# Rebalancing the counting steps between ScalarE and VectorE, spreading the zero-fill DMAs of the aggregate scratch over the edge loop, and moving the node-phase hand-over point

A Trainium2 kernel in raw Bass, reviewed for correctness before it was run.

## The reference

~~~python
import numpy as np
import jax
import jax.numpy as jnp
def _softmax(x, axis=-1):
    return jax.nn.softmax(x, axis=axis)
def _gelu(x):
    return jax.nn.gelu(x, approximate=True)
def _silu(x):
    return jax.nn.silu(x)
def _sigmoid(x):
    return jax.nn.sigmoid(x)
def _layernorm(x, axis=-1, eps=1e-05):
    m = jnp.mean(x, axis=axis, keepdims=True)
    v = jnp.var(x, axis=axis, keepdims=True)
    return (x - m) / jnp.sqrt(v + eps)
def _scatter_add(tgt, idx, src, axis=0):
    return tgt.at[idx].add(src)
def _segment_sum(src, seg, n):
    return jax.ops.segment_sum(src, seg, n)
kernel_name = 'mk_gnn_resnorm_d1_gnn_r64_a62aba'
def setup_inputs(seed: int=0):
    np.random.seed(seed)
    _w = jnp.asarray
    def _rec_inputs():
        import jax
        import jax.numpy as jnp
        _gk = jax.random.key(seed)
        x = -0.0003713 + 1 * jax.random.normal(jax.random.fold_in(_gk, 1), (100000, 128), jnp.float32)
        src = jax.random.randint(jax.random.fold_in(_gk, 2), (50000,), 0, 100000, jnp.int32)
        dst = jnp.minimum((100000 * jax.random.uniform(jax.random.fold_in(_gk, 3), (50000,)) ** 2.0).astype(jnp.int32), 99999)
        _o = jnp.argsort(dst, stable=True)
        src = src[_o]
        dst = dst[_o]
        edge_attr_64 = 0.000155561 + 1.00019 * jax.random.normal(jax.random.fold_in(_gk, 11), (50000, 64), jnp.float32)
        return (x, src, dst, edge_attr_64)
    x, src, dst, edge_attr_64 = _rec_inputs()
    def _L0_gnn_setup():
        import jax, jax.numpy as jnp
        import numpy as np
        N, E, D, ED = (100000, 9375, 128, 64)
        RMS_EPS = 1.1920929e-07
        DEG_POWER = 0.5
        key = jax.random.key(seed)
        ks = jax.random.split(key, 12)
        s = 0.05
        return {'x': jax.random.normal(ks[0], (N, D), jnp.float32), 'edge_index': jax.random.randint(ks[1], (2, E), 0, N, jnp.int32), 'edge_attr': jax.random.normal(ks[2], (E, ED), jnp.float32), 'W1n': jax.random.normal(ks[3], (D, D), jnp.float32) * s, 'b1n': jnp.zeros((D,), jnp.float32), 'W2n': jax.random.normal(ks[4], (D, D), jnp.float32) * s, 'b2n': jnp.zeros((D,), jnp.float32), 'W1e': jax.random.normal(ks[5], (ED, D), jnp.float32) * s, 'b1e': jnp.zeros((D,), jnp.float32), 'W2e': jax.random.normal(ks[6], (D, D), jnp.float32) * s, 'b2e': jnp.zeros((D,), jnp.float32), 'gin_eps': jnp.float32(0.0), 'rms_w': jnp.ones((D,), jnp.float32)}
    _L0_gnn_all = _L0_gnn_setup()
    _L0_gnn_in = {k: v for k, v in _L0_gnn_all.items() if k in ('W1n', 'b1n', 'W2n', 'b2n', 'W1e', 'b1e', 'W2e', 'b2e', 'gin_eps', 'rms_w')}
    del _L0_gnn_all
    return {'x': x, 'src': src, 'dst': dst, 'edge_attr_64': edge_attr_64, 'L0_gnn_W1n': _L0_gnn_in['W1n'], 'L0_gnn_b1n': _L0_gnn_in['b1n'], 'L0_gnn_W2n': _L0_gnn_in['W2n'], 'L0_gnn_b2n': _L0_gnn_in['b2n'], 'L0_gnn_W1e': _L0_gnn_in['W1e'], 'L0_gnn_b1e': _L0_gnn_in['b1e'], 'L0_gnn_W2e': _L0_gnn_in['W2e'], 'L0_gnn_b2e': _L0_gnn_in['b2e'], 'L0_gnn_gin_eps': _L0_gnn_in['gin_eps'], 'L0_gnn_rms_w': _L0_gnn_in['rms_w']}
def reference(x, src, dst, edge_attr_64, L0_gnn_W1n, L0_gnn_b1n, L0_gnn_W2n, L0_gnn_b2n, L0_gnn_W1e, L0_gnn_b1e, L0_gnn_W2e, L0_gnn_b2e, L0_gnn_gin_eps, L0_gnn_rms_w):
    import jax
    import jax.numpy as jnp
    def _L0_gnn_ref(x, edge_index, edge_attr, W1n, b1n, W2n, b2n, W1e, b1e, W2e, b2e, gin_eps, rms_w):
        import jax, jax.numpy as jnp
        import numpy as np
        N, E, D, ED = (100000, 9375, 128, 64)
        RMS_EPS = 1.1920929e-07
        DEG_POWER = 0.5
        src, dst = (edge_index[0], edge_index[1])
        n = x.shape[0]
        deg = jnp.maximum(jnp.zeros((n,), x.dtype).at[dst].add(1.0), 1.0)
        edge_weight = (deg[src] * deg[dst]) ** (-DEG_POWER)
        edge_msg = jax.nn.relu(edge_attr @ W1e + b1e) @ W2e + b2e
        messages = (x[src] + edge_msg) * edge_weight[:, None]
        agg = jax.ops.segment_sum(messages, dst, num_segments=n)
        combined = (1.0 + gin_eps) * x + agg
        h = jax.nn.relu(combined @ W1n + b1n) @ W2n + b2n
        out = h + x
        out = out * jax.lax.rsqrt(jnp.mean(out * out, axis=-1, keepdims=True) + RMS_EPS) * rms_w
        return out
    edge_index = jnp.stack([src, dst])
    x = _layernorm(x + _L0_gnn_ref(x, edge_index, edge_attr_64, L0_gnn_W1n, L0_gnn_b1n, L0_gnn_W2n, L0_gnn_b2n, L0_gnn_W1e, L0_gnn_b1e, L0_gnn_W2e, L0_gnn_b2e, L0_gnn_gin_eps, L0_gnn_rms_w), axis=-1)
    return x
_drawn_inputs = setup_inputs
def setup_inputs(seed=0):
    import zlib
    import numpy as np
    out = dict(_drawn_inputs(seed))
    spreads = {'L0_gnn_b1n': (0.0, 0.413),
     'L0_gnn_b2n': (0.0, 0.1),
     'L0_gnn_b1e': (0.0, 2.0),
     'L0_gnn_b2e': (0.0, 2.0),
     'L0_gnn_rms_w': (1.0, 0.2)}
    factors = {'edge_attr_64': 6.833, 'L0_gnn_W1e': 6.826, 'L0_gnn_W2e': 5.415}
    for name, (base, spread) in spreads.items():
        noise = np.random.default_rng([zlib.crc32(name.encode()), seed]).standard_normal(out[name].shape)
        drawn = base * np.exp(spread * noise) if base else spread * noise
        out[name] = jnp.asarray(drawn.astype(out[name].dtype))
    for name, factor in factors.items():
        out[name] = (out[name] * factor).astype(out[name].dtype)
    return out
~~~

## The kernel before

This version passed the check below.

Parts that the change does not touch are left out, as marked.

~~~python
import concourse.bass as bass
from concourse import mybir
from contextlib import ExitStack
class Count:
    def __init__(self, i, per, base, first=1, last=2):
        self.i, self.per, self.base, self.first, self.last = i, per, base, first, last
    def __add__(self, k):
        return Count(self.i, self.per, self.base + k, self.first, self.last)
    def __sub__(self, k):
        return Count(self.i, self.per, self.base - k, self.first, self.last)
    def __mul__(self, k):
        return Count(self.i, self.per * k, self.base * k, self.first, self.last)
    def __floordiv__(self, k):
        assert self.per % k == 0
        return Count(self.i, self.per // k, self.base // k, self.first, self.last)
    def below(self, limit):
        lo, hi = self.per * self.first + self.base, self.per * (self.last - 1) + self.base
        assert hi < limit or lo >= limit
        return hi < limit
    def value(self):
        return self.i * self.per + self.base if self.base >= 0 else self.i * self.per - -self.base
def build(nc, x, src, dst, edge_attr, W1n, b1n, W2n, b2n, W1e, b1e, W2e, b2e, gin_eps, rms_w, out):
# ... lines 23 to 26 left out
    ALU = mybir.AluOpType
    ACT = mybir.ActivationFunctionType
    P = 128
    N, D = x.shape
    E, ED = edge_attr.shape
    RMS_EPS = 1.1920929e-07
    EPS_FLOOR = 1e-12
    LN_EPS = 1e-05
    TB = 4
    W = TB * P
    EQUAL = 7
    T = -(-E // (P * EQUAL * 2 * TB)) * EQUAL * 2 * TB
    TG = T // EQUAL
    TF = TG // 2
    SEG = P * TG
    G = EQUAL + 1
    TILES = [TF, TF] + [TG] * (G - 2)
    FIRST = [sum(TILES[:s]) for s in range(G)]
    ENDS = [sum(TILES[:s + 1]) for s in range(G)]
    START = [P * (T - ENDS[s]) for s in range(G)]
    BATCHES = T // TB
    END_BATCH = [n // TB for n in ENDS]
    PAIRS = BATCHES // 2
    REST = E - START[0]
    FULL_P, LAST_T = REST // TF, REST % TF
    assert 0 < FULL_P < P and 0 < LAST_T and TF % TB == 0 and BATCHES % 2 == 0
    NO_NODE = 2 * N
    XS = 34
    ER = 4
    SUMP = 4
    SPILL_LAG = 7
    ACT_SPILLS = 2
    CHUNK = 14
    STAGES = 3
    CHUNKS = T // CHUNK
    assert TF % CHUNK == 0 and T % CHUNK == 0
    DR = 4
    JOIN_STEP = 5
    JOIN_AT = 2
    ROWS = FULL_P // 32 * 32
    SKIP = 1000000.0
    BIG = 65536.0
    LOW = 2 * P
    HIGH = -(-N // LOW)
    HIGH += HIGH % 2
    CS = 4
    KEYS_AT, KEYS_TURN_AT, LISTS_AT, TURN_AT, JOINS_AT, OPS = 1, 3, 8, 40, 46, 2
    CHUNK_BITS = 2
    KCH = 1 << CHUNK_BITS
    KEYS = KCH * P
    HIGHS = -(-N // KEYS)
    DIGIT = 2048
    CANDS = -(-E // DIGIT)
    COLS = HIGHS + CANDS
    assert COLS <= W // 2 and 2 * HIGH <= HIGHS * KCH and HIGH <= W and DIGIT * CANDS < 65504
    assert E < 65504 and (N + P) * 2 < 2 ** 24
    NPP = N // P
    NREM = N - NPP * P
    BN = 16
    SPB = BN // TB
    BROWS = BN * P
    BLOCKS = -(-N // BROWS)
    LASTC = (N - (BLOCKS - 1) * BROWS) // P
    assert 0 < LASTC < BN and NREM
    STEPS = SPB * BLOCKS
    XR, AR = 4, 4
    RR, ZR = 4, 16
    OUT_LAG = 6
    OR = 4
    SPLIT = BLOCKS - 4
    PAIRED = (BLOCKS - 4) // 2 * 2
    MIX_ALONE, END_ALONE = 136, 120
    EARLY, EARLY_FROM, EARLY_EVERY = 0, 392, 1
    assert EARLY_FROM + EARLY * EARLY_EVERY <= T and EARLY <= TG + JOIN_AT
    assert MIX_ALONE <= SPLIT * SPB and END_ALONE <= SPLIT * SPB
    agg_d = nc.dram_tensor("agg_scratch", (N + P, D), f32)
    agg_rows = agg_d[:, :]
    key_d = nc.dram_tensor("src_key_scratch", (T * P,), f16)
    spill_d = nc.dram_tensor("sums_scratch", (P, T, D), f32)
    with ExitStack() as ctx:
        def sb(name, shape, dt=f32):
            return ctx.enter_context(nc.sbuf_tensor(name, shape, dt))
        def sem(name):
            return ctx.enter_context(nc.semaphore(name))
        def sems(name, n):
            return [sem(f"{name}{i}") for i in range(n)]
        ident = sb("ident", [P, P])
        iota_i = sb("iota_i", [P, HIGH], i32)
        iota_h = sb("iota_h", [P, HIGH], f16)
        key_i = sb("key_i", [P, KCH], i32)
        key_no = sb("key_no", [P, KCH])
        iota_x = sb("iota_x", [P, COLS], f16)
        ones_b = sb("ones_b", [P, P], bf16)
        w1e = sb("w1e", [2 * ED, D])
        w2e = sb("w2e", [D, D])
        w1n = sb("w1n", [D, D])
        w2n = sb("w2n", [D, D])
# ... lines 124 to 141 left out
        def sb(name, shape, dt=f32):
            return counting.enter_context(nc.sbuf_tensor(name, shape, dt))
# ... lines 144 to 149 left out
        def sb(name, shape, dt=f32):
            return listing.enter_context(nc.sbuf_tensor(name, shape, dt))
# ... lines 152 to 154 left out
        def sb(name, shape, dt=f32):
            return ctx.enter_context(nc.sbuf_tensor(name, shape, dt))
        staged = sb("staged", [P, STAGES, CHUNK, D])
        persistent, early = ctx, ctx.enter_context(ExitStack())
        def sb(name, shape, dt=f32):
            return early.enter_context(nc.sbuf_tensor(name, shape, dt))
        xs = sb("xs", [P, XS, TB, D])
        zeros = sb("zeros", [P, BN, D])
        dst_x = sb("dst_x", [P, T + 2 * G], i32)
        dst_hi = sb("dst_hi", [P, T])
# ... lines 165 to 192 left out
        digits = sb("digits", [P, KCH, COLS], f16)
        ea = sb("ea", [P, ER, 2 * TB, ED])
        highq = sb("highq", [P, ER, 2 * W], f16)
        eaT = sb("eaT", [2 * ED, 2, W // 2])
        stepping = early.enter_context(ExitStack())
        def sb(name, shape, dt=f32):
            return stepping.enter_context(nc.sbuf_tensor(name, shape, dt))
        steps = sb("steps", [P, CS, TB, LOW], f16)
        stepping.close()
        def sb(name, shape, dt=f32):
            return early.enter_context(nc.sbuf_tensor(name, shape, dt))
        picks = sb("picks", [P, 2, KCH, W], f16)
        summing = early.enter_context(ExitStack())
        def sb(name, shape, dt=f32):
            return summing.enter_context(nc.sbuf_tensor(name, shape, dt))
# ... lines 208 to 225 left out
        def sb(name, shape, dt=f32):
            return early.enter_context(nc.sbuf_tensor(name, shape, dt))
# ... lines 228 to 233 left out
        def sb(name, shape, dt=f32):
            return persistent.enter_context(nc.sbuf_tensor(name, shape, dt))
        xn = sb("xn", [P, XR, BN, D])
        ag = sb("ag", [P, AR, BN, D])
        cT = sb("cT", [P, 2, W])
        hn = sb("hn", [P, 2, W])
        res = sb("res", [P, RR, TB, D])
        squares = sb("squares", [P, TB, D])
        xsc = sb("xsc", [P, 2, TB, D])
        on = sb("on", [P, OR, BN, D])
        z = sb("z", [P, ZR, TB, D])
        ssq = sb("ssq", [P, 4, BN])
        rms = sb("rms", [P, 4, TB])
        stats = sb("stats", [P, 4, BN, 6])
        mean2 = sb("mean2", [P, 2, BN])
        apart2 = sb("apart2", [P, 2, BN])
        within = sb("within", [P, 2, BN])
        between = sb("between", [P, 2, BN])
        total = sb("total", [P, 2, BN])
        variance = sb("variance", [P, 2, BN])
        spread = sb("spread", [P, 2, BN])
        neg_mean = sb("neg_mean", [P, 4, BN])
        offset = sb("offset", [P, 4, BN])
        rstd = sb("rstd", [P, 4, BN])
        ps = [ctx.enter_context(nc.psum_tensor(f"bank{i}", [P, 512], f32)) for i in range(8)]
        src_padded = sem("src_padded")
# ... lines 260 to 270 left out
        zero_set = sem("zero_set")
        agg_zeroed = sems("agg_zeroed", 2)
        dchain = sem("dchain")
        bias_ready = sem("bias_ready")
# ... lines 275 to 282 left out
        high_hot = sem("high_hot")
        steps_ready = sem("steps_ready")
        counted = sem("counted")
        cnt_ready = sem("cnt_ready")
# ... lines 287 to 294 left out
        lists_ready = sem("lists_ready")
        ea_in = sems("ea_in", ER)
        xs_in = sems("xs_in", XS)
        highq_in = sems("highq_in", ER)
        picks_ready = sem("picks_ready")
        last_squared = sem("last_squared")
# ... lines 301 to 373 left out
        def run_nodes(eng, step, tail, alone_too=True):
            unroll = SPB * XR
            rounds = PAIRED * SPB // unroll
            first = min(MIX_ALONE + 6, END_ALONE + 18) // unroll
            then = -(-max(MIX_ALONE + 8, END_ALONE + 22) // unroll)
            def written(lo, hi):
                for n in range(lo, hi):
# ... lines 381 to 395 left out
        def mixed_alone(m):
            return below(m, MIX_ALONE)
        def ended_alone(m):
            return below(m, END_ALONE)
        def paired(n, u, lag):
            K = (n - lag) // (2 * SPB)
            return u % (2 * SPB) == lag % (2 * SPB) and (not isinstance(K, int) or 0 <= K < PAIRED // 2)
        def pair_slots(u, lag):
            return (u - lag) // (2 * SPB) % 2 * 2
        def single(k):
            return isinstance(k, int) and PAIRED <= k < BLOCKS and not late(k)
        def act_share(w):
            return TB - 2 if w % SPB == SPB - 1 else TB - 1
        def late(B):
            return isinstance(B, int) and B >= BLOCKS - 2
        def scaled_steps(n, u, lag, near):
            if not isinstance(n, int) or n < STEPS + 4:
                return [(n - lag, u - lag)] if live(n - lag, STEPS) else []
            def reached(i):
                return min(STEPS + 4 - lag + 2 * (i - STEPS - 4), i - near)
            return [(m, m) for m in range(reached(n), min(reached(n + 1), STEPS))]
        def block_loads(B, ring):
            return (B // ring + 1 + (isinstance(B, int) and B == BLOCKS - 1)) * 16
        def ag_landed(B, slot):
            return block_loads(B, AR) - 16 * (slot == 0)
        def place(n, u):
            return n // SPB, (u // SPB) % XR, (u // SPB) % AR, (u % SPB) * TB
        ZERO_FIRST, ZERO_THEN = 8, 20
        ZERO_AHEAD = len(agg_zeroed)
        ZERO_TILES = -(-NPP // BN)
        ZERO_DMAS = ZERO_TILES + 2
        WEIGHTS = 9
        COUNTS = (0, 1, 6)
        def count_bank(b, j):
            return ps[COUNTS[(2 * b + j // 2) % 3]][:, j % 2 * (W // 2):j % 2 * (W // 2) + COLS]
        DST_DMAS = G + 2
        def runs(tile, more=0):
            two = 2 * (TF + more)
            return [tile[:, 0:two].rearrange("p (g t) -> p g t", t=TF + more),
                    tile[:, two:T + more * G].rearrange("p (g t) -> p g t", t=TG + more)]
        GROUPS_OF = (slice(0, 2), slice(2, G))
        def groups_by(b):
            return sum(e <= b for e in END_BATCH)
        def pieces(q):
            lo, hi = q * 2 * TB, (q + 1) * 2 * TB
            return [(s, max(lo, FIRST[s]), min(hi, ENDS[s])) for s in range(G) if max(lo, FIRST[s]) < min(hi, ENDS[s])]
        ROW_BANKS = ((2, 3), (4, 5), (6, 7))
        def h_bank(f):
            return ps[7 if f else 3][:, 0:W // 2]
        def last_rows(s, lo, hi):
            return max(0, min(hi, LAST_T) - lo) if s == 0 else 0
        def ea_dmas(q):
            return sum(1 if s else 3 if last_rows(s, lo, hi) else 2 for s, lo, hi in pieces(q))
        def ea_loaded(b):
            q = b // 2
            return 16 * sum(ea_dmas(k) for k in range(q % ER, q + 1, ER))
        ag_zero = agg_d[0:NPP * P, :].rearrange("(p i) d -> p i d", p=P)
        def block_rows(t, B):
            lo, w = (N - BROWS * (B + 1), BN) if B < BLOCKS - 1 else (NREM, LASTC)
            return t[lo:lo + w * P, :].rearrange("(p i) d -> p i d", p=P)
        def store_step(eng, B, o, k):
            c, w = k * TB, min(TB, LASTC - k * TB)
            eng.wait_ge(fin_dve, SPB + k + 1)
            eng.wait_ge(fin_last, B * SPB + min(k + 1, SPB - 1))
            eng.dma_start(block_rows(out, B)[:, c:c + w, :], on[:, o, c:c + w, :]).then_inc(out_sent[o], 16)
        @block.sync
        def _(sp):
# ... lines 463 to 473 left out
            sp.wait_ge(dst_in, DST_DMAS * 16)
            def zero(first, last):
                for k in range(first, min(last, ZERO_TILES)):
                    c, w = k * BN, min(BN, NPP - k * BN)
                    need(sp, agg_zeroed[k % ZERO_AHEAD], 16 * (k // ZERO_AHEAD))
                    sp.dma_start(ag_zero[:, c:c + w, :], zeros[:, 0:w, :]).then_inc(agg_zeroed[k % ZERO_AHEAD], 16)
            zero(0, 2)
            for o, i in ((w1e[0:ED, :], W1e), (w1e[ED:2 * ED, :], W1e), (w2e[:, :], W2e), (w1n[:, :], W1n), (w2n[:, :], W2n),
                         (b1e_c[:, :], b1e.rearrange("(p o) -> p o", o=1)),
# ... lines 483 to 491 left out
            for k, b2 in ((0, b2e), (1, b2n)):
                sp.dma_start(bias_r[:, k, :], b2.rearrange("(o d) -> o d", o=1).partition_broadcast(3)).then_inc(bias_in, 16)
            zero(2, ZERO_FIRST)
            sp.wait_ge(high_ready, 1)
            sp.dma_start(key_d[:].rearrange("(b c) -> b c", c=W), high_b[:, :]).then_inc(high_out, 16)
            zero(ZERO_FIRST, ZERO_THEN)
            def row_loads(q):
                need(sp, picks_ready, (q - ER + 1) * 2)
                need(sp, last_picked, (q - ER + 1) * 2)
                sp.dma_start(highq[:, q % ER, :],
                             key_d[q * 2 * W:(q + 1) * 2 * W].rearrange("(o c) -> o c", o=1).partition_broadcast(P)
                             ).then_inc(highq_in[q % ER], 16)
            def edge_loads(q):
                def rows(lo, hi, s, t, n):
                    c = t - q * 2 * TB
                    sp.dma_start(ea[lo:hi, q % ER, c:c + n, :].rearrange("p t d -> p (t d)"),
                                 bass.AP(edge_attr.tensor, (START[s] + lo * TILES[s] + t - FIRST[s]) * ED,
                                         [[TILES[s] * ED, hi - lo], [1, n * ED]])).then_inc(ea_in[q % ER], 16)
                need(sp, eaT_done, (q - ER + 1) * 2)
                for s, t, end in pieces(q):
                    if s > 0:
                        rows(0, P, s, t, end - t)
                    else:
                        rows(0, 112, s, t, end - t)
                        rows(112, FULL_P, s, t, end - t)
                        if last_rows(s, t, end):
                            rows(FULL_P, FULL_P + 1, s, t, last_rows(s, t, end))
            def spill(q):
                sp.wait_ge(summed, (q + 1) * 2 * TB)
                need(sp, spilled[q % 2], 16 * (q // 2))
                sp.dma_start(spill_d[:, q * 2 * TB:(q + 1) * 2 * TB, :], sums[:, q % SUMP, :, :]).then_inc(spilled[q % 2], 16)
            sp.wait_ge(high_out, 16)
            sp.wait_ge(ea_padded, 1)
            for q in range(ER):
                row_loads(q)
                edge_loads(q)
            zero(ZERO_THEN, ZERO_TILES)
            sp.dma_start(agg_d[NPP * P:N, :], zeros[0:NREM, 0, :]).then_inc(agg_zeroed[ZERO_TILES % ZERO_AHEAD], 16)
            sp.dma_start(agg_d[N:N + P, :], zeros[:, 0, :]).then_inc(agg_zeroed[(ZERO_TILES + 1) % ZERO_AHEAD], 16)
            for q in range(ER, PAIRS):
                edge_loads(q)
                row_loads(q)
                if q >= SPILL_LAG:
                    spill(q - SPILL_LAG)
            def load_block(tile, slot, whole, B, landed):
                if B == BLOCKS - 1:
                    sp.dma_start(tile[:, slot, 0:LASTC, :], block_rows(whole, B)).then_inc(landed, 16)
                    sp.dma_start(tile[0:NREM, slot, LASTC, :], whole[0:NREM, :]).then_inc(landed, 16)
                else:
                    sp.dma_start(tile[:, slot, :, :], block_rows(whole, B)).then_inc(landed, 16)
            sp.wait_ge(msg_ready, 2 * XS + SPB * XR)
            for B in range(XR):
                load_block(xn, B, x, B, xn_in[B])
            for q in range(PAIRS - SPILL_LAG, PAIRS - ACT_SPILLS):
                spill(q)
            sp.wait_ge(thr_ready, 1)
            def wait_for_groups(B):
                groups = sp.value_load(thr_i[0:1, B:B + 1], min_val=16, max_val=16 * G)
                sp.wait_ge(group_done, groups)
            wait_for_groups(0)
            sp.wait_ge(msg_ready, 2 * XS + SPB * (XR + 1))
            for h in range(SPB):
                sp.dma_start(ag[:, 0, h * TB:(h + 1) * TB, :], block_rows(agg_d, 0)[:, h * TB:(h + 1) * TB, :]
                             ).then_inc(ag_first[h], 16)
            for q in range(2):
                sp.wait_ge(spilled[q], 16 * len(range(q, PAIRS, 2)))
            for B in range(BLOCKS + OUT_LAG):
                if 0 < B < BLOCKS:
                    need(sp, cT_done, (B - AR + 1) * SPB)
                    if B == 1:
                        sp.wait_ge(msg_ready, BATCHES)
                    wait_for_groups(B)
                    load_block(ag, B % AR, agg_d, B, ag_in[B % AR])
                if XR <= B < BLOCKS:
                    sp.wait_ge(z_ready, (B - XR + 1) * SPB)
                    load_block(xn, B % XR, x, B, xn_in[B % XR])
                C, o = B - OUT_LAG, (B - OUT_LAG) % OR
                if C == BLOCKS - 1:
                    for k in range(SPB // 2):
                        store_step(sp, C, o, k)
                    sp.wait_ge(fin_dve, 2 * SPB)
                    sp.dma_start(out[0:NREM, :], on[0:NREM, o, LASTC, :]).then_inc(out_sent[o], 16)
                elif C >= 0:
                    sp.wait_ge(fin_ready, (C + 1) * SPB)
# ... lines 576 to 579 left out
            for o in range(OR):
                blocks = len(range(o, BLOCKS, OR))
                sp.wait_ge(out_sent[o], 16 * (blocks + SPB * int((BLOCKS - 1) % OR == o)))
        @block.gpsimd
        def _(pool):
# ... lines 585 to 614 left out
            def chunk_scatters(k):
                return 16 * sum(CHUNK - ((c + 1) * CHUNK in ENDS) for c in range(k % STAGES, k + 1, STAGES))
            def reload(k):
                if k >= CHUNKS:
# ... lines 619 to 630 left out
                    reload(k + STAGES - 1)
                if t + 1 in ENDS:
                    return
                pool.indirect_dma_start(out=agg_rows,
                                        out_offset=bass.IndirectOffsetOnAxis(ap=sca_i[:, t:t + 1], axis=0),
                                        in_=staged[:, k % STAGES, j, :], in_offset=None,
                                        bounds_check=N - 1, oob_is_err=False).then_inc(scattered[k % STAGES], 16)
            def join(s):
                last = ENDS[s] // CHUNK - 1
                pool.wait_ge(joined_ready, s + 1)
                for k in range(last - STAGES + 2, last + 1):
                    pool.wait_ge(scattered[k % STAGES], chunk_scatters(k))
                if s == G - 1:
                    pool.wait_ge(scattered[(last - STAGES + 1) % STAGES], chunk_scatters(last - STAGES + 1))
                need(pool, group_done, 16 * s)
                pool.indirect_dma_start(out=agg_rows, out_offset=bass.IndirectOffsetOnAxis(ap=fin_i[:, s:s + 1], axis=0),
                                        in_=joined[:, s, :], in_offset=None, bounds_check=N + P - 1,
                                        oob_is_err=True, compute_op=ALU.add).then_inc(group_done, 16)
            def scatter_on(t):
                if t - JOIN_AT in ENDS:
                    join(ENDS.index(t - JOIN_AT))
                scatter(t)
            pool.wait_ge(src_first, 48)
            for t in range(XS * TB):
                gather(t)
            for k in range(ZERO_AHEAD):
                pool.wait_ge(agg_zeroed[k], 16 * len(range(k, ZERO_DMAS, ZERO_AHEAD)))
            for t in range(XS * TB, T):
                gather(t)
                if t == EARLY_FROM - 1:
                    for k in range(STAGES - 1):
                        reload(k)
                e, off = divmod(t - EARLY_FROM, EARLY_EVERY)
                if 0 <= e < EARLY and off == EARLY_EVERY - 1:
                    scatter_on(e)
            for t in range(EARLY, T):
                scatter_on(t)
            join(G - 1)
            def node_step(n, u):
                m, s = n - 6, (u - 6) % 4
                if live(m, STEPS) and not mixed_alone(m):
                    _, xsl, _, h = place(m, u - 6)
                    pool.wait_ge(rms_ready, at(m + 1))
                    need(pool, z_ready, m - 1)
                    apart(pool, pool_passed)
                    for j in range(TB):
                        last = pool.tensor_scalar(xsc[:, s % 2, j, :], xn[:, xsl, h + j, :], rms[:, s, j:j + 1], 1.0,
                                                  ALU.mult, ALU.mult)
                    last.then_inc(xsc_ready, 1)
                for m, w in scaled_steps(n, u, 20, 15):
                    if ended_alone(m):
                        continue
                    if isinstance(m, int) and m == END_ALONE:
                        pool.wait_ge(fin_ready, END_ALONE)
                    v, B, o, h = w % ZR, m // SPB, (w // SPB) % OR, (w % SPB) * TB
                    tiles = range(TB - 1 if not isinstance(B, int) or B < SPLIT else 2)
# ... lines 687 to 697 left out
                    if tiles:
                        last.then_inc(fin_ready, 1)
            run_nodes(pool, node_step, 15, alone_too=False)
            pool.wait_ge(group_done, 16 * G)
        @block.scalar
        def _(act):
            def dst_rows(lo, hi, s, first, n):
                c = FIRST[s] + 2 * s + first
                act.dma_start(dst_x[lo:hi, c:c + n],
                              bass.AP(dst.tensor, START[s] + lo * TILES[s] + first - 1, [[TILES[s], hi - lo], [1, n]])
                              ).then_inc(dst_in, 16)
            act.wait_ge(dst_padded, 1)
            dst_rows(0, FULL_P, 0, 0, TF + 2)
            dst_rows(FULL_P, FULL_P + 1, 0, 0, LAST_T + 1)
            for s in range(1, G - 1):
                dst_rows(0, P, s, 0, TILES[s] + 2)
            dst_rows(0, 1, G - 1, 1, TG + 1)
            dst_rows(1, P, G - 1, 0, TG + 2)
            act.wait_ge(consts, 4)
            act.activation(iota_h[:, :], iota_i[:, :], ACT.Copy).then_inc(iota_set, 1)
            act.wait_ge(dst_cols, 1)
            act.wait_ge(iota_set, 1)
            def count_step(b):
                s = b % CS
                need(act, counted, b - CS + 1)
                for j in range(TB - 1):
                    act.activation(steps[:, s, j, :], iota_h[:, 0:LOW], ACT.Sign,
                                   bias=dst_step[:, b * TB + j:b * TB + j + 1]).then_inc(steps_ready, 1)
            for b in range(BATCHES):
                count_step(b)
                if b == KEYS_AT:
                    act.wait_ge(src_parts, 1)
                    act.activation(src_key[:, :], src_key_i[:, :], ACT.Copy).then_inc(src_cols, 1)
                    act.activation(src_top[:, :], src_top_i[:, :], ACT.Copy).then_inc(src_cols, 1)
                if b == KEYS_AT + 2:
                    act.activation(dst_f[:, :], dst_x[:, :], ACT.Copy).then_inc(dst_set, 1)
                if b == KEYS_AT + 3:
                    act.wait_ge(high_turned, 1)
                    act.activation(high_b[:, :], ps[2][0:BATCHES, :], ACT.Copy).then_inc(high_ready, 1)
            def take_inputs(b, u):
                act.wait_ge(eaT_done, at(b + 1))
                need(act, h_done, b - 1)
                act.activation(eaT[:, u % 2, :], ps[2][:, 0:W // 2], ACT.Copy).then_inc(eaT_ready, 1)
            def square_last(b):
                act.wait_ge(highq_in[b // 2 % ER], (b // (2 * ER) + 1) * 16)
                need(act, last_picked, b)
                act.activation(far_key[:, :], highq[:, b // 2 % ER, b % 2 * W:(b % 2 + 1) * W], ACT.Square,
                               bias=key_neg[:, 0:1]).then_inc(last_squared, 1)
            def pick_last(b):
                act.wait_ge(last_squared, b + 1)
                need(act, second_counted, b - 1)
# ... lines 749 to 804 left out
            def node_step(n, u):
# ... lines 806 to 824 left out
                if paired(n, u, 18):
                    K = (n - 18) // (2 * SPB)
# ... lines 827 to 858 left out
        def _(dve):
# ... lines 860 to 864 left out
            dve.memset(dst_x[:, :], NO_NODE).then_inc(dst_padded, 1)
            dve.memset(zeros[:, :, :], 0.0).then_inc(zero_set, 1)
            dve.memset(ea[ROWS:P, :, :, :], 0.0).then_inc(ea_padded, 1)
            dve.memset(rms_eps[:, :], RMS_EPS)
# ... lines 869 to 880 left out
            WIDTHS = (TF, TG)
# ... lines 882 to 1057 left out
                dve.tensor_copy(cand_key[:, :], cand_part_i[:, 0, :])
                yield
                dve.tensor_copy(iota_x[:, HIGHS:COLS], cand_part_i[:, 1, :])
                yield
                dve.wait_ge(wts_in, 16 * WEIGHTS)
                link(dve.tensor_scalar(eps1[:, :], eps1[:, :], 1.0, None, ALU.add))
                yield
                dve.tensor_scalar(eps_sign[:, :], eps1[:, :], 0.0, 2.0, ALU.is_ge, ALU.mult)
                yield
                link(dve.scalar_tensor_tensor(eps_abs[:, :], eps1[:, :], -1.0, eps1[:, :], ALU.mult, ALU.max))
                yield
                link(dve.tensor_scalar(eps_abs[:, :], eps_abs[:, :], EPS_FLOOR, None, ALU.max))
                yield
                link(dve.scalar_tensor_tensor(eps1[:, :], eps_sign[:, :], -1.0, eps_abs[:, :], ALU.add, ALU.mult))
                yield
                dve.tensor_scalar(w1n[:, :], w1n[:, :], eps1[:, 0:1], None, ALU.mult)
                yield
                dve.reciprocal(eps_inv[:, :], eps1[:, :]).then_inc(eps_ready, 1)
                yield
            lists, joins = make_lists(), make_joins()
            def count_step(b):
                s = b % CS
                need(dve, counted, b - CS + 1)
                for j in range(TB):
                    t = b * TB + j
                    if j < TB - 1:
                        dve.tensor_scalar(oh_hi[:, s, j, :], iota_h[:, :], dst_hi[:, t:t + 1], None,
                                          ALU.is_equal).then_inc(high_hot, 1)
                    else:
                        dve.tensor_scalar(steps[:, s, j, :], iota_h[:, 0:LOW], dst_low[:, b:b + 1], 0.5,
                                          ALU.is_ge, ALU.subtract)
                        dve.tensor_scalar(oh_hi[:, s, j, :], iota_h[:, :], dst_hi[:, t:t + 1], 2.0,
                                          ALU.is_equal, ALU.mult).then_inc(high_hot, 1)
                    if j % (TB // OPS) == 0 and LISTS_AT <= b:
                        next(lists if b < JOINS_AT else joins, None)
            for b in range(BATCHES):
                if b == TURN_AT:
                    for _ in lists:
                        pass
                if b == KEYS_AT:
                    dve.wait_ge(src_first, 48)
                    dve.wait_ge(src_rest, 16 * (G - 1))
                    dve.tensor_scalar(src_key_i[:, :], src_x[:, :], KEYS - 1, None, ALU.bitwise_and)
                    dve.tensor_scalar(src_top_i[:, :], src_x[:, :], 7 + CHUNK_BITS, None, ALU.arith_shift_right
                                      ).then_inc(src_parts, 1)
                count_step(b)
            for _ in joins:
                pass
            dve.tensor_tensor(change[:, 1:P], ident[:, 1:P], ident[:, 0:P - 1], ALU.subtract)
            dve.tensor_copy(change[:, 0:1], ident[:, 0:1])
            link(dve.memset(corner[:, :, :], 0.0))
# ... lines 1109 to 1113 left out
            def pick_column(b, c):
                return dve.tensor_scalar(picks[:, b % 2, c, :], highq[:, b // 2 % ER, b % 2 * W:(b % 2 + 1) * W], key_no[:, c:c + 1], None, ALU.is_equal)
            def pick_columns(b):
                dve.wait_ge(highq_in[0], 16)
# ... lines 1118 to 1177 left out
            for b in range(BATCHES + 4):
                picking, found, mixed, adding = b + 1 < BATCHES, 0 <= b - 1 < BATCHES, 0 <= b - 2 < BATCHES, b >= 4
                if picking:
                    dve.wait_ge(highq_in[(b + 1) // 2 % ER], ((b + 1) // (2 * ER) + 1) * 16)
                    need(dve, second_counted, b)
                for c in range(3 + TB):
# ... lines 1184 to 1236 left out
            def node_step(n, u):
# ... lines 1238 to 1324 left out
                if live(m, STEPS) and not mixed_alone(m):
                    dve.wait_ge(xsc_ready, at(m + 1 - MIX_ALONE))
                    dve.wait_ge(q_ready, at(m + 1))
                    need(dve, fin_ready, m - ZR + 1)
# ... lines 1329 to 1332 left out
                if paired(n, u, 16):
                    K = (n - 16) // (2 * SPB)
# ... lines 1335 to 1340 left out
                        dve.wait_ge(rstd_ready, at(B + 1))
                        need(dve, out_sent[o], B // OR * 16)
                    for j in range(TB - act_share(v)):
                        last = dve.tensor_scalar(on[:, o, h + j, :], z[:, v, j, :], neg_mean[:, v // SPB, h + j:h + j + 1],
                                                 rstd[:, v // SPB, h + j:h + j + 1], ALU.add, ALU.mult)
                    last.then_inc(fin_ready, 1)
                m, v = n - 16, (u - 16) % ZR
                if late(m // SPB) and m < STEPS:
                    B, o, h = m // SPB, ((u - 16) // SPB) % OR, ((u - 16) % SPB) * TB
                    dve.wait_ge(rstd_ready, B + 1)
                    need(dve, out_sent[o], B // OR * 16)
                    for j in (0, 1) if B == BLOCKS - 1 else (2,):
                        last = dve.tensor_scalar(on[:, o, h + j, :], z[:, v, j, :],
                                                 neg_mean[:, v // SPB, h + j:h + j + 1],
                                                 rstd[:, v // SPB, h + j:h + j + 1], ALU.add, ALU.mult)
                    last.then_inc(fin_dve, 1)
            for q in range(2):
                dve.wait_ge(spilled[q], 16 * len(range(q, PAIRS, 2)))
            run_nodes(dve, node_step, 16)
        @block.tensor
        def _(pe):
            def count_step(b):
                s = b % CS
                for j in range(TB):
                    pe.wait_ge(high_hot, b * TB + j + 1)
                    pe.wait_ge(steps_ready, b * (TB - 1) + min(j + 1, TB - 1))
                    first, end = b == 0 and j == 0, b == BATCHES - 1 and j == TB - 1
                    for half in range(2):
                        last = pe.matmul(ps[half][:, 0:HIGH], steps[:, s, j, half * P:(half + 1) * P], oh_hi[:, s, j, :],
                                         start=first, stop=end)
                last.then_inc(counted, 1)
            def turn_rows():
                pe.wait_ge(high_ready, 1)
                pe.wait_ge(ends_ready, 1)
                for k in range(3):
                    for s in range(G):
                        last = pe.transpose(ps[ROW_BANKS[k][s // TB]][:, s % TB * P:(s % TB + 1) * P], rows_b[:, k, s, :],
                                            ident[:, :])
                last.then_inc(ends_turned, 1)
            def turn_keys():
                pe.wait_ge(ident_s, 1)
                pe.wait_ge(src_cols, 1)
                for j in range(TB):
                    last = pe.transpose(ps[2][0:BATCHES, j * P:(j + 1) * P],
                                        src_key[:, :].rearrange("p (b j) -> p j b", j=TB)[:, j, :], ident[:, :])
                last.then_inc(high_turned, 1)
            for b in range(BATCHES):
                if b == KEYS_TURN_AT:
                    turn_keys()
                if b == TURN_AT:
                    turn_rows()
# ... lines 1392 to 1404 left out
            def turn_inputs(b, u):
                pe.wait_ge(ea_in[b // 2 % ER], ea_loaded(b))
                for j in range(0, TB, 2):
                    last = pe.transpose(ps[2][:, j // 2 * P:(j // 2 + 1) * P],
                                        ea[:, b // 2 % ER, b % 2 * TB + j:b % 2 * TB + j + 2, :].rearrange("p t d -> p (t d)"),
                                        ident[:, :])
                last.then_inc(eaT_done, 1)
# ... lines 1412 to 1438 left out
            def join_tails(s, b):
                q, k = (ENDS[s] - 1) // (2 * TB) % SUMP, (ENDS[s] - 1) % (2 * TB)
                pe.wait_ge(summed, ENDS[s])
                pe.wait_ge(h_ready, min(b + 1, BATCHES))
                pe.matmul(ps[3][:, 0:D], same[:, s, :], sums[:, q, k, :], start=True, stop=True
                          ).then_inc(tails_summed, 1)
# ... lines 1445 to 1498 left out
_INS = ['x', 'src', 'dst', 'edge_attr_64', 'L0_gnn_W1n', 'L0_gnn_b1n', 'L0_gnn_W2n', 'L0_gnn_b2n', 'L0_gnn_W1e',
        'L0_gnn_b1e', 'L0_gnn_W2e', 'L0_gnn_b2e', 'L0_gnn_gin_eps', 'L0_gnn_rms_w']
def kernel(**inputs):
# ... lines 1502 to 1507 left out
    for name in _INS:
# ... lines 1509 to 1511 left out
        args.append(nc.dram_tensor(f"in_{name}", a.shape, _mybir.dt.from_np(a.dtype), kind="ExternalInput").ap())
    out = nc.dram_tensor("out_0", arrays["in_x"].shape, _mybir.dt.float32, kind="ExternalOutput").ap()
# ... lines 1514 to 1517 left out
~~~

## The change

ScalarE now builds all four step tiles of every even counting batch and three of every odd one, which takes some load off VectorE. The tensor engine's wait count follows through `act_tiles_by`. The zero fill of `agg_d` no longer goes out in one burst ahead of the edge loop: one tile is issued per pair of batches, and GpSimd waits for the zeros only once its last gather has been issued. `MIX_ALONE` moves from 136 to 138, so VectorE mixes two more node steps by itself before GpSimd joins.

~~~diff
--- before.py
+++ after.py
@@ -94,9 +94,9 @@
     OUT_LAG = 6
     OR = 4
     SPLIT = BLOCKS - 4
     PAIRED = (BLOCKS - 4) // 2 * 2
-    MIX_ALONE, END_ALONE = 136, 120
+    MIX_ALONE, END_ALONE = 138, 120
     EARLY, EARLY_FROM, EARLY_EVERY = 0, 392, 1
     assert EARLY_FROM + EARLY * EARLY_EVERY <= T and EARLY <= TG + JOIN_AT
     assert MIX_ALONE <= SPLIT * SPB and END_ALONE <= SPLIT * SPB
     agg_d = nc.dram_tensor("agg_scratch", (N + P, D), f32)
@@ -419,16 +419,20 @@
         def ag_landed(B, slot):
             return block_loads(B, AR) - 16 * (slot == 0)
         def place(n, u):
             return n // SPB, (u // SPB) % XR, (u // SPB) % AR, (u % SPB) * TB
-        ZERO_FIRST, ZERO_THEN = 8, 20
+        ZERO_FIRST, ZERO_THEN = 8, 16
+        ZERO_TILES = -(-NPP // BN)
         ZERO_AHEAD = len(agg_zeroed)
-        ZERO_TILES = -(-NPP // BN)
         ZERO_DMAS = ZERO_TILES + 2
         WEIGHTS = 9
         COUNTS = (0, 1, 6)
         def count_bank(b, j):
             return ps[COUNTS[(2 * b + j // 2) % 3]][:, j % 2 * (W // 2):j % 2 * (W // 2) + COLS]
+        def act_tiles(b):
+            return TB - b % 2
+        def act_tiles_by(b):
+            return sum(act_tiles(k) for k in range(b))
         DST_DMAS = G + 2
         def runs(tile, more=0):
             two = 2 * (TF + more)
             return [tile[:, 0:two].rearrange("p (g t) -> p g t", t=TF + more),
@@ -524,16 +528,16 @@
             sp.wait_ge(ea_padded, 1)
             for q in range(ER):
                 row_loads(q)
                 edge_loads(q)
-            zero(ZERO_THEN, ZERO_TILES)
-            sp.dma_start(agg_d[NPP * P:N, :], zeros[0:NREM, 0, :]).then_inc(agg_zeroed[ZERO_TILES % ZERO_AHEAD], 16)
-            sp.dma_start(agg_d[N:N + P, :], zeros[:, 0, :]).then_inc(agg_zeroed[(ZERO_TILES + 1) % ZERO_AHEAD], 16)
             for q in range(ER, PAIRS):
                 edge_loads(q)
                 row_loads(q)
+                zero(ZERO_THEN + q - ER, ZERO_THEN + q - ER + 1)
                 if q >= SPILL_LAG:
                     spill(q - SPILL_LAG)
+            sp.dma_start(agg_d[NPP * P:N, :], zeros[0:NREM, 0, :]).then_inc(agg_zeroed[ZERO_TILES % ZERO_AHEAD], 16)
+            sp.dma_start(agg_d[N:N + P, :], zeros[:, 0, :]).then_inc(agg_zeroed[(ZERO_TILES + 1) % ZERO_AHEAD], 16)
             def load_block(tile, slot, whole, B, landed):
                 if B == BLOCKS - 1:
                     sp.dma_start(tile[:, slot, 0:LASTC, :], block_rows(whole, B)).then_inc(landed, 16)
                     sp.dma_start(tile[0:NREM, slot, LASTC, :], whole[0:NREM, :]).then_inc(landed, 16)
@@ -652,13 +656,13 @@
                 scatter(t)
             pool.wait_ge(src_first, 48)
             for t in range(XS * TB):
                 gather(t)
-            for k in range(ZERO_AHEAD):
-                pool.wait_ge(agg_zeroed[k], 16 * len(range(k, ZERO_DMAS, ZERO_AHEAD)))
             for t in range(XS * TB, T):
                 gather(t)
                 if t == EARLY_FROM - 1:
+                    for k in range(ZERO_AHEAD):
+                        pool.wait_ge(agg_zeroed[k], 16 * len(range(k, ZERO_DMAS, ZERO_AHEAD)))
                     for k in range(STAGES - 1):
                         reload(k)
                 e, off = divmod(t - EARLY_FROM, EARLY_EVERY)
                 if 0 <= e < EARLY and off == EARLY_EVERY - 1:
@@ -719,9 +723,9 @@
             act.wait_ge(iota_set, 1)
             def count_step(b):
                 s = b % CS
                 need(act, counted, b - CS + 1)
-                for j in range(TB - 1):
+                for j in range(act_tiles(b)):
                     act.activation(steps[:, s, j, :], iota_h[:, 0:LOW], ACT.Sign,
                                    bias=dst_step[:, b * TB + j:b * TB + j + 1]).then_inc(steps_ready, 1)
             for b in range(BATCHES):
                 count_step(b)
@@ -1079,9 +1083,9 @@
                 s = b % CS
                 need(dve, counted, b - CS + 1)
                 for j in range(TB):
                     t = b * TB + j
-                    if j < TB - 1:
+                    if j < act_tiles(b):
                         dve.tensor_scalar(oh_hi[:, s, j, :], iota_h[:, :], dst_hi[:, t:t + 1], None,
                                           ALU.is_equal).then_inc(high_hot, 1)
                     else:
                         dve.tensor_scalar(steps[:, s, j, :], iota_h[:, 0:LOW], dst_low[:, b:b + 1], 0.5,
@@ -1362,9 +1366,9 @@
             def count_step(b):
                 s = b % CS
                 for j in range(TB):
                     pe.wait_ge(high_hot, b * TB + j + 1)
-                    pe.wait_ge(steps_ready, b * (TB - 1) + min(j + 1, TB - 1))
+                    pe.wait_ge(steps_ready, act_tiles_by(b) + min(j + 1, act_tiles(b)))
                     first, end = b == 0 and j == 0, b == BATCHES - 1 and j == TB - 1
                     for half in range(2):
                         last = pe.matmul(ps[half][:, 0:HIGH], steps[:, s, j, half * P:(half + 1) * P], oh_hi[:, s, j, :],
                                          start=first, stop=end)
~~~

## The check

The check is the build for the chip, then a run in the instruction-level simulator with its race detector on. The run must end, and the outputs must be finite and agree with the reference within bounds. The ways it can end:

A. it passes
B. a data race: two accesses to the same memory (SBUF, PSUM or DRAM) that nothing orders, a PSUM bank conflict among them
C. a semaphore race: a wait that different increments can meet, or an increment or clear that is not ordered with a wait and can change what the wait sees
D. deadlock or hang: instructions wait on each other for ever, whether the build finds the cycle, the simulator stops, or the run times out
E. NaN or inf turns up in an output or on the way
F. wrong values: finite, but they differ from the reference by more than the check allows
G. a read of memory that was never written or still holds another tile's data, or an access out of bounds
H. the build refuses the kernel: no space, an operand or instruction that the hardware rules do not allow, or a check of the builder such as low-precision accumulation
I. the chip stops the program with an error

## The review, before the run

Sizes: T=392, BATCHES=98, PAIRS=49, NPP=781, ZERO_TILES=49, ZERO_DMAS=51, BLOCKS=49, STEPS=196, PAIRED=44.

**Zero fill, coverage.** `zero(0, 2)`, `zero(2, 8)` and `zero(8, 16)` run first. The loop then issues tile `16 + q - 4` for q=4..48, which is 16..60. `min(last, ZERO_TILES)` cuts this at 48, reached at q=36. No tile is missed or repeated. The two tail DMAs take semaphores 1 and 0. Totals are 26 and 25 DMAs, matching `len(range(k, 51, 2))`. Each semaphore has one zero DMA in flight when `need` waits on it, so no partial count can satisfy a wait.

**Zero fill, deadlock.** The tail DMAs now follow `spill(41)`, which needs `summed` at 336 and so needs gathers well past tile 136. GpSimd no longer stops at tile 136. Its wait sits under `t == EARLY_FROM - 1`, t=391, after the last gather is issued. A gather needs only a free `xs` slot; batch 97 needs about 64 messages done. There is no cycle. Leaving the wait at 136 would have hung.

**Zero fill, order with readers of `agg_d`.** With EARLY=0, every `scatter_on` comes after t=391. SP reads `agg_d` only after `group_done`, which GpSimd's join DMAs raise after the zeros wait. Untouched rows are covered by the same chain.

**Reuse of `zeros`.** If the stack allocator restarts at the base of `early`, `xn`+`ag`+`cT` take 68 KiB, exactly the size of `xs`. `hn` and the first half of `res` then lie on `zeros`. Zero DMAs now read `zeros` much later, so this needs closing. `hn` follows the combined input, which needs `ag_first`, then `group_done`, then GpSimd's zeros wait. The early `xn` prefetch touches only `xs` bytes. Ordered.

**Counting semaphores.** `act_tiles` is 4 for even b and 3 for odd b. ScalarE increments `steps_ready` 7 times per two batches, 343 in all. PE waits for `act_tiles_by(b) + min(j + 1, act_tiles(b))`: b=0, j=3 waits for 4; b=1 waits for 5, 6, 7, 7; b=2 starts at 8. For odd b, j=3, VectorE writes the step before the `oh_hi` that raises `high_hot`, as before.

**Step buffers.** ScalarE's new write to `steps[:, s, 3, :]` is behind `need(act, counted, b - CS + 1)`, and slots keep batch parity because CS=4. `picks` later lies over `steps`. `counted` follows PE's wait for the fourth ScalarE tile, so it still orders those writes.

**Counting values.** VectorE's form is ±0.5 against a one-hot of 2. ScalarE's is Sign against a one-hot of 1. The products agree, and both branches switch on the same predicate.

**Least trusted place.** Column 3 of each even batch in `dst_step` was never read before, and its producer is not shown. The index `b * TB + j` implies T columns, and a single full-width operation is the natural way to fill them. If it filled only three of four columns, the new read would hit unwritten SBUF.

**MIX_ALONE=138.** In `run_nodes`, `first` stays min(144,138)//16=8. `then` becomes ceil(146/16)=10 instead of 9. Steps 128..159 are written out and the second loop has one trip, 160..175. With one trip, `lo` equals `hi` in `below`, so its assertion holds; in the first loop VectorE's largest m is 120. GpSimd's first mixed step is m=138, and VectorE waits for `m + 1 - MIX_ALONE`=1. The `xsc` slots go by parity, guarded by `z_ready` at m-1. Nothing visible needs MIX_ALONE to be a multiple of 4.

**Remaining risk.** The unshown gather code might have relied on the removed wait for `src_rest`. However, the first 136 gathers already reach into segments 1 to 3, so that wait must be inside `gather`.

Chances: A 0.88, B 0.04, C 0.01, D 0.02, E 0.01, F 0.01, G 0.02, H 0.01, I 0.00.

Forecast: A.

## The result

The version passed the check.

## An earlier try

An earlier version of this change failed with a semaphore race:

~~~text
SemaphoreRace: SP (I-151) waits for semaphore $113 agg_zeroed0 >= 144, which can be met by SP (I-130) (incremented it to 144) and also by SP (I-137) (incremented it to 160): on hardware the wait may pass after either.
~~~

From that version to this one:

~~~diff
--- before.py
+++ after.py
@@ -523,26 +523,26 @@
             def spill(q):
                 sp.wait_ge(summed, (q + 1) * 2 * TB)
                 need(sp, spilled[q % 2], 16 * (q // 2))
                 sp.dma_start(spill_d[:, q * 2 * TB:(q + 1) * 2 * TB, :], sums[:, q % SUMP, :, :]).then_inc(spilled[q % 2], 16)
             sp.wait_ge(high_out, 16)
             sp.wait_ge(ea_padded, 1)
             for q in range(ER):
                 row_loads(q)
                 edge_loads(q)
-            sp.dma_start(agg_d[NPP * P:N, :], zeros[0:NREM, 0, :]).then_inc(agg_zeroed[ZERO_TILES % ZERO_AHEAD], 16)
-            sp.dma_start(agg_d[N:N + P, :], zeros[:, 0, :]).then_inc(agg_zeroed[(ZERO_TILES + 1) % ZERO_AHEAD], 16)
             for q in range(ER, PAIRS):
                 edge_loads(q)
                 row_loads(q)
                 zero(ZERO_THEN + q - ER, ZERO_THEN + q - ER + 1)
                 if q >= SPILL_LAG:
                     spill(q - SPILL_LAG)
+            sp.dma_start(agg_d[NPP * P:N, :], zeros[0:NREM, 0, :]).then_inc(agg_zeroed[ZERO_TILES % ZERO_AHEAD], 16)
+            sp.dma_start(agg_d[N:N + P, :], zeros[:, 0, :]).then_inc(agg_zeroed[(ZERO_TILES + 1) % ZERO_AHEAD], 16)
             def load_block(tile, slot, whole, B, landed):
                 if B == BLOCKS - 1:
                     sp.dma_start(tile[:, slot, 0:LASTC, :], block_rows(whole, B)).then_inc(landed, 16)
                     sp.dma_start(tile[0:NREM, slot, LASTC, :], whole[0:NREM, :]).then_inc(landed, 16)
                 else:
                     sp.dma_start(tile[:, slot, :, :], block_rows(whole, B)).then_inc(landed, 16)
             sp.wait_ge(msg_ready, 2 * XS + SPB * XR)
             for B in range(XR):
                 load_block(xn, B, x, B, xn_in[B])
~~~

## Which parts matter

Each of these was run through the same check:

- the change without its part at lines 528 to 536 (from `zero(ZERO_THEN, ZERO_TILES)`) of the kernel before: passed the check
- the change without its part at lines 656 to 657 (from `for k in range(ZERO_AHEAD):`) of the kernel before: deadlocked ("DeadlockException: Deadlock detected! / simulate(): machine quiescent with 23 timeline(s) still parked — deadlock: /   core 0 I-11601: parked on SemWait { wait: SyncWait { sync_type: semaphore, id: 142, ant_name: Some("xs_in0"), wait_mode: sem_ge_imm, wait_value: Some(128), wait_reg: None }, receive_overhead_ns: 11 }")
- the change without its part at lines 1083 to 1366 (from `if j < TB - 1:`) of the kernel before: failed with a data race ("RaceCondition: Single-core race (core 0) / WRITE(steps) without proper synchronization with prior op WRITE(steps) which is DVE instruction #16, but this WRITE is only synchronized with DVE instructions through #12. / Prior Instruction I-9870 : DVE TensorScalarPtr out=[dt.float16@steps_set+768:[[4096, 128], [1, 256]]] in=[dt.float16@iota_h_set:[[392, 128], [1, 256]], dt.float32@dst_low_set:[[98, 128], [1, 1]], 0.5] op0=AluOpType.is_ge reverse0=False op1=AluOpType.subtract reverse1=False apply_transpose=False is_tensor_scalar_addr=False is_scalar_tensor_te")

## Why

The version passed. An earlier try and three runs with one part left out show which lines the pass depends on.

**Tail zero DMAs after the last `zero` call.** `zero` counts on one DMA at a time per semaphore: `need(sp, agg_zeroed[k % ZERO_AHEAD], 16 * (k // ZERO_AHEAD))`. The two tail DMAs carry no such wait. They use `agg_zeroed[1]` and `agg_zeroed[0]`, since ZERO_TILES is 49.

In the earlier try they were issued before the `q` loop. Tiles 0, 2, ..., 14 bring semaphore 0 to 128. By issue order the tail adds the ninth increment, to 144, and tile 16 at q=4 adds the tenth, to 160. Tile 18 at q=6 needs 16 * 9 = 144. That matches the tool's text: "waits for semaphore $113 agg_zeroed0 >= 144", met at 144 and "also" at 160. One extra increment had shifted every later count by one DMA.

With the tails last, the printed code awaits only full totals after them. Semaphore 0 gets 25 tiles and a tail, 416. Semaphore 1 gets 24 tiles and a tail, 400. GpSimd waits for exactly these.

Spreading the fill is not needed for correctness. Without the part at lines 528 to 536, all tiles and then the tails are issued before the loop, and that passed too.

**GpSimd's wait for the zeros.** In GpSimd's code the old wait stands after gather 135 and before gather 136. In SP's code tile 48 is issued at q=36 and the tails after the loop. Before that, q=24 runs `spill(17)`, which waits for `summed` at 144 tiles, more than the 136 gathered.

So with the old wait kept, GpSimd waits for zero DMAs that SP has not issued, and SP is held by work that needs GpSimd's next gathers. SP stops at q=24 at the latest. An earlier stop in `edge_loads` or `row_loads` is possible and not settled.

The run with the old wait kept deadlocked, with an instruction parked on `xs_in0` at 128. That fits batch 34, the second use of slot 0: eight gathers of 16 each. In the passing version the wait stands at `t == EARLY_FROM - 1`, after the last gather and before any scatter, since EARLY is 0.

**One writer for each step column.** ScalarE writes `range(act_tiles(b))`, and VectorE writes the rest under `if j < act_tiles(b)`. With VectorE's and PE's part left out, VectorE still wrote column 3 of every batch, and the run failed with a race on `steps`.

The prior write is at `steps_set+768`. As LOW is 256, that is slot 0, column 3, so b is a multiple of 4 and therefore even. In even batches ScalarE writes that column too, and it is the only other writer of `steps` in the printed code.

In the passing version both engines wait on `counted` before a slot is reused. PE waits for `act_tiles_by(b) + min(j + 1, act_tiles(b))`, which ends at 343, ScalarE's exact total. A wrong PE formula alone was not run.

**Not settled.** No run isolates MIX_ALONE=138. The pass shows that column 3 of `dst_step` in even batches held usable values, but its producer is among the lines left out. The late reads of `zeros` beside tiles that may share its memory were accepted by the race detector, but no run took away what orders them. The counts also put tile 16's wait for 128 in doubt in the earlier try. Why the tool named tile 18's wait is not shown.

## On a chip

On a chip the increments of one DMA arrive separately, and the Trainium skill's page "DMA: Bandwidth & Descriptors" warns that two DMAs in flight on one semaphore can meet a wait early. By the printed code only full totals are awaited after the tail DMAs, so that hazard looks closed there. Whether the spread fill or the shifted ScalarE load saves time is shown by nothing above.

## The review in hindsight

The forecast was right. One of its steps was later borne out by a run: "Leaving the wait at 136 would have hung". The note that "both branches switch on the same predicate" was made about values; the run with VectorE's and PE's part left out showed that the predicate also decides who may write `steps`.

The step that closed C is right for this version, but leaves unsaid what it rests on: "Each semaphore has one zero DMA in flight when `need` waits on it, so no partial count can satisfy a wait." It holds because the tail DMAs, which have no `need`, are issued after the last `zero` call. The review had just noted that they share semaphores 1 and 0, but treated their move only as a deadlock question. Counting tile 18's wait with the tails ahead of the loop (128, then 144, then 160) would have shown that their place after the last `zero` call is what keeps the waits sound.

The doubt about `dst_step` was fairly placed, given that its producer was not visible.

## What to carry to other kernels

When DMAs that share a counted semaphore are reordered, list for each wait every increment that can be in flight, since DMAs need not complete in issue order, and check whether the count can be reached early; a DMA that nothing orders after the counted ones should not be in flight at an intermediate wait whose count leaves it out. When a producer's work is spread through a loop, recheck each wait for its total: a wait placed before work that the loop itself needs can deadlock. When work moves from one engine to another, change both writers and the reader's count by one shared rule, or two engines may write the same slot.
